# A change to a kernel

A Trainium2 kernel in raw Bass. Each change is traced through the code before it is run; then its result is given, and at the end why.

## The inputs

From the reference program:

~~~python
kernel_name = 'mk_adj_resnorm_d4_adj_512_0ef04c'
~~~

The reference program's inputs, by name, type and shape:

~~~text
x: float32 [128, 64, 512]
adj: float32 [128, 64, 64]
nodemask: bool [128, 64]
L0_gnn_W1: float32 [1024, 512]
L0_gnn_b1: float32 [1024]
L0_gnn_gamma: float32 [1024]
L0_gnn_beta: float32 [1024]
L0_gnn_W2: float32 [512, 1024]
L0_gnn_b2: float32 [512]
L1_gnn_w: float32 [512, 512]
L1_gnn_a: float32 [512]
L2_gnn_W1: float32 [512, 512]
L2_gnn_b1: float32 [512]
L2_gnn_W2: float32 [512, 512]
L2_gnn_b2: float32 [512]
L2_gnn_W3: float32 [512, 512]
L2_gnn_b3: float32 [512]
L3_gnn_W_qkv: float32 [512, 1536]
L3_gnn_W_out: float32 [512, 512]
L3_gnn_b_out: float32 [512]
~~~

## The kernel

This version passes the check below. Parts that the changes do not touch are left out, as marked.

~~~python
import itertools
import math
from contextlib import ExitStack
import concourse.bass as bass
from concourse import mybir
from concourse.alu_op_type import AluOpType as ALU
F32 = mybir.dt.float32
F32R = mybir.dt.float32r
U8 = mybir.dt.uint8
ACT = mybir.ActivationFunctionType
AX = mybir.AxisListType
P = 128
C = 64
D = 512
DH = 1024
# ... lines 16 to 18 left out
KD, KH = D // P, DH // P
# ... lines 20 to 25 left out
def hypergraph_and_pairwise(nc, semaphores, x, adj, W1T, b1, gamma, beta, W2T, b2, w, wT, a, x2, slots, later):
# ... lines 27 to 32 left out
    with ExitStack() as ctx:
        def sb(name, shape, dt=F32):
            return ctx.enter_context(nc.sbuf_tensor(name, shape, dt))
        def sem(name):
            semaphores.append(nc.alloc_semaphore(name))
            return semaphores[-1]
        W1h, W1l = sb("W1h", [P, KD, DH], F32R), sb("W1l", [P, KD, DH], F32R)
        W2h, W2l = sb("W2h", [P, KH, D], F32R), sb("W2l", [P, KH, D], F32R)
        Wh, Wl = sb("Wh", [P, KD, D], F32R), sb("Wl", [P, KD, D], F32R)
        ident = sb("ident", [P, P])
        ones = sb("ones", [P, 2])
        b1_all = sb("b1_all", [P, DH])
        b2_all = sb("b2_all", [P, D])
        v_all = sb("v_all", [P, D])
        wa_all = sb("wa_all", [P, D])
        ubias = sb("ubias", [P, CH, D])
# ... lines 49 to 60 left out
        X = sb("X", [P, CH, D])
# ... lines 62 to 64 left out
        VE, RS, S, RI, CI = range(5)
# ... lines 66 to 68 left out
        ps = [ctx.enter_context(nc.psum_tensor(f"ps{c}", [P, 2, D], F32)) for c in range(CH)]
# ... lines 70 to 72 left out
        psA, psB = [ps[c][:, 0, :] for c in range(CH)], [ps[c][:, 1, :] for c in range(CH)]
        def halves(c):
            return ps[c][:, :, 0:KD * C].rearrange("p g (k j) -> p k g j", k=KD)
        def by_graph(W, c, n=KD):
            return W[:, c, 0:n * P].rearrange("p (k g j) -> p k g j", k=n, g=2)
        consts_ok, ident0, b2_half = sem("consts_ok"), sem("ident0"), sem("b2_half")
        vec_in, split_hi, split_lo, v_ps, v_sb, wa_ps, wa_sb = map(sem, (
            "vec_in", "split_hi", "split_lo", "v_ps", "v_sb", "wa_ps", "wa_sb"))
        load_in = [sem(f"load_in{i}") for i in range(KH // 2 + KD + 2)]
        wT_in = sem("wT_in")
        later_in = sem("later_in")
        adj_in = sem("adj_in")
        x_in = [sem(f"x_in{c}") for c in range(CH)]
        x2_stored = [sem(f"x2_stored{c}") for c in range(CH)]
        (at_ok, ht_ok, cnt_ok, cntm_ok, binv_ok, hb_ok, hn_ok, hw_ok, dn_ok, dmx_ok, drec_ok, din_ok, h_ok,
# ... lines 88 to 90 left out
         af_ok, t3_ps, t3h, ri_ok, t3_sb, y3_ps, z2, bn3, mv3, ve3, rs3, x2_ok) = map(sem, (
# ... lines 92 to 117 left out
        need_W2 = min([i for i, e in enumerate(START) if e[0] in ("u", "y2", "x1")] or [len(START)])
# ... lines 119 to 122 left out
        def _(sp):
# ... lines 124 to 138 left out
            sp.dma_start(b2_all[:, :], b2.partition_broadcast(P)).then_inc(vec_in, 16)
            sp.dma_start(b1_all[:, :], b1.partition_broadcast(P)).then_inc(vec_in, 16)
            for c in range(CH):
                sp.sem_inc(x2_stored[c], 16)
            for n, (src, raw, _, _, _) in enumerate(pieces):
# ... lines 144 to 148 left out
            for n, src in enumerate(later):
                sp.wait_ge(split_lo, n + 1)
                sp.dma_start(two(slots[n]), src).then_inc(later_in, 16)
            def store(t0):
                for c in range(CH):
                    sp.wait_ge(x2_ok, t0 + (c + 1))
                    sp.dma_start(x2[bass.ds(t0 + c, 1)].rearrange("a r d -> (a r) d"), R[:, c, 0:D]).then_inc(x2_stored[c], 16)
# ... lines 156 to 170 left out
        def _(pool):
# ... lines 172 to 178 left out
            pool.tensor_scalar(b2_all[:, :], b2_all[:, :], 0.5, None, ALU.mult).then_inc(b2_half, 1)
            def alone(sem, value):
                pool.wait_ge(consts_ok, 3)
                pool.wait_ge(sem, value)
            def rstd(c, n, mv, ve, eps):
                alone(mv, n[c])
                pool.tensor_scalar(col(c, VE), col(c, MV + 1), eps, None, ALU.add).then_inc(ve, 1)
# ... lines 186 to 192 left out
            def u(c, n):
                pool.wait_ge(tx_ps, n[c])
                pool.wait_ge(bias_ok, n[c])
                pool.tensor_tensor(X[:, c, :], X[:, c, :], ubias[:, c, :], ALU.add).then_inc(u_ok, 1)
# ... lines 197 to 221 left out
        def _(act):
            def evacuate_S(each, curs):
# ... lines 224 to 226 left out
                for g, half in enumerate(halfs):
                    last = act.copy(NX[half, :, C:2 * C], ps[0][half, g, 0:CH * C].rearrange("p (c i) -> p c i", c=CH))
                last.then_inc(S_sb, 1)
            def txe(c, n):
                act.wait_ge(tx_ps, n[c])
                act.copy(by_graph(Th, c), halves(c)).then_inc(t1h, 1)
            def relu(c, n):
                act.wait_ge(b1_A, n[c])
                act.activation(R[:, c, 0:D], R[:, c, 0:D], ACT.Relu).then_inc(r_sbA, 1)
                act.wait_ge(b1_B, n[c])
                act.activation(R[:, c, D:DH], R[:, c, D:DH], ACT.Relu).then_inc(r_sbB, 1)
# ... lines 238 to 240 left out
            def t2e(c, n):
                act.wait_ge(t2_psA, n[c])
                act.copy(by_graph(Th, c, KH)[:, :, 0, :], psA[c].rearrange("p (k j) -> p k j", k=KH)).then_inc(t2hA, 1)
                act.copy(by_graph(Th, c, KH)[:, :, 1, :], psB[c].rearrange("p (k j) -> p k j", k=KH)).then_inc(t2hB, 1)
            def f(c, n):
                act.wait_ge(sb_ps, n[c])
                for g, half in enumerate(halfs):
# ... lines 248 to 251 left out
            def t3e(c, n):
                act.wait_ge(t3_ps, n[c])
                act.copy(by_graph(Th, c), halves(c)).then_inc(t3h, 1)
            def w(i):
                _, raw, hi, _, scaled = pieces[i]
                act.wait_ge(load_in[i], 16)
                if scaled is None:
                    act.copy(hi, raw).then_inc(split_hi, 1)
# ... lines 260 to 264 left out
                if i == first_scaled + scaled_pieces - 1:
                    act.wait_ge(v_ps, scaled_pieces)
                    act.mul(v_all[:, :], psB[CH - 1][:, :], 0.5).then_inc(v_sb, 1)
                    act.wait_ge(wa_ps, 1)
                    act.mul(wa_all[:, :], psB[CH - 1][:, :], 0.125).then_inc(wa_sb, 1)
            def steps(entries, it, reg):
                at, each = counts(it, reg), [reg(it + (a + 1)) for a in (0, 1)]
                for step, c, ahead in entries:
# ... lines 273 to 275 left out
                    if step == "S":
                        evacuate_S(each[ahead], None if entries is START else at[ahead - 1][CH - 1])
# ... lines 278 to 294 left out
        def _(dve):
            def alone(sem, value):
                dve.wait_ge(consts_ok, 3)
                dve.wait_ge(sem, value)
# ... lines 299 to 329 left out
            def txe(c, n):
                dve.wait_ge(t1h, n[c])
                dve.tensor_tensor(by_graph(Tl, c), halves(c), by_graph(Th, c).bitcast(F32), ALU.subtract).then_inc(t1_sb, 1)
            def relu(c, n, stored):
                dve.wait_ge(r_psA, n[c])
                dve.wait_ge(x2_stored[c], stored)
                dve.scalar_tensor_tensor(R[:, c, 0:D], psA[c][:, :], cu(c, DIN), b1_all[:, 0:D], ALU.mult, ALU.add).then_inc(b1_A, 1)
                dve.wait_ge(r_psB, n[c])
                dve.scalar_tensor_tensor(R[:, c, D:DH], psB[c][:, :], cu(c, DIN), b1_all[:, D:DH], ALU.mult, ALU.add).then_inc(b1_B, 1)
            def u(c, n):
                dve.wait_ge(cur_ok, n[c])
                dve.scalar_tensor_tensor(ubias[:, c, :], v_all[:, :], cu(c, G1), b2_all[:, :], ALU.mult, ALU.add).then_inc(bias_ok, 1)
            def st1(c, n):
                dve.wait_ge(r_sbA, n[c])
                dve.bn_stats(col(c, BN, 6), R[:, c, 0:D])
                dve.wait_ge(r_sbB, n[c])
                dve.bn_stats(col(c, BN + 6, 6), R[:, c, D:DH]).then_inc(bn1, 1)
# ... lines 347 to 349 left out
                dve.tensor_scalar(R[:, c, :], R[:, c, :], col(c, MV), None, ALU.subtract).then_inc(rc_ok, 1)
            def t2e(c, n):
                dve.wait_ge(t2hA, n[c])
                dve.tensor_tensor(by_graph(Tl, c, KH)[:, :, 0, :], psA[c].rearrange("p (k j) -> p k j", k=KH),
                                  by_graph(Th, c, KH)[:, :, 0, :].bitcast(F32), ALU.subtract)
                dve.wait_ge(t2hB, n[c])
                dve.tensor_tensor(by_graph(Tl, c, KH)[:, :, 1, :], psB[c].rearrange("p (k j) -> p k j", k=KH),
                                  by_graph(Th, c, KH)[:, :, 1, :].bitcast(F32), ALU.subtract).then_inc(t2_sb, 1)
            def stats(c, n, bn, mv):
                dve.bn_stats(col(c, BN, 6), R[:, c, 0:D]).then_inc(bn, 1)
                alone(bn, n[c])
                dve.bn_aggr(col(c, MV, 2), col(c, BN, 6)).then_inc(mv, 1)
            def z_first(c, n):
                dve.wait_ge(y2_ps, n[c])
                dve.wait_ge(u_ok, n[c])
                dve.scalar_tensor_tensor(R[:, c, 0:D], psA[c][:, :], cu(c, DINH), X[:, c, :], ALU.mult, ALU.add).then_inc(z1, 1)
                dve.wait_ge(z1, n[c])
                stats(c, n, bn2, mv2)
            def x1(c, n):
                dve.wait_ge(rs2, n[c])
                dve.tensor_scalar(R[:, c, D:DH], R[:, c, 0:D], col(c, MV), col(c, RS), ALU.subtract, ALU.mult).then_inc(x1_ok, 1)
                dve.wait_ge(x1_ok, n[c])
                dve.tensor_tensor_reduce(R[:, c, 0:D], R[:, c, D:DH], wa_all[:, :], 1.0, 0.0, ALU.mult, ALU.add,
# ... lines 373 to 378 left out
            def t3e(c, n):
                dve.wait_ge(t3h, n[c])
                for g, half in enumerate(halfs):
# ... lines 382 to 385 left out
                dve.tensor_tensor(by_graph(Tl, c), halves(c), by_graph(Th, c).bitcast(F32), ALU.subtract).then_inc(t3_sb, 1)
            def z_second(c, n, after):
                dve.wait_ge(y3_ps, n[c])
                dve.wait_ge(t3_sb, n[c])
                dve.scalar_tensor_tensor(R[:, c, 0:D], psA[c][:, :], col(c, CI), R[:, c, D:DH], ALU.mult, ALU.add).then_inc(z2, 1)
                dve.wait_ge(z2, after[c])
                stats(c, n, bn3, mv3)
            def x2_norm(c, n):
                dve.wait_ge(rs3, n[c])
                dve.tensor_scalar(R[:, c, 0:D], R[:, c, 0:D], col(c, MV), col(c, RS), ALU.subtract, ALU.mult).then_inc(x2_ok, 1)
            dve.wait_ge(consts_ok, 3)
            def w(i):
# ... lines 398 to 401 left out
                if scaled is None:
                    dve.tensor_tensor(lo, raw, hi.bitcast(F32), ALU.subtract).then_inc(split_lo, 1)
                else:
                    dve.wait_ge(v_ps, i - first_scaled + 1)
                    for k in range(2):
                        last = dve.scalar_tensor_tensor(lo[:, k, :], raw[:, k, :], gam[:, scaled + k:scaled + k + 1],
                                                        hi[:, k, :].bitcast(F32), ALU.mult, ALU.subtract)
# ... lines 409 to 415 left out
            def steps(entries, it, reg):
                at, stored = counts(it, reg), [reg(it * 16 + 16 * (a + 1)) for a in (0, 1)]
                each, loaded = [reg(it + (a + 1)) for a in (0, 1)], [reg(it * (16 * ADJ_LOADS) + 16 * ADJ_LOADS * (a + 1)) for a in (0, 1)]
                for step, c, ahead in entries:
# ... lines 420 to 422 left out
                    if step == "h":
                        h(each[ahead], loaded[ahead], None if entries is START else at[ahead - 1][CH - 1])
# ... lines 425 to 452 left out
        def _(pe):
            pe.wait_ge(consts_ok, 3)
            def alone(sem, value):
                pe.wait_ge(consts_ok, 3)
                pe.wait_ge(sem, value)
            def products(out, terms, start=True):
                for i, (lhsT, rhs) in enumerate(terms):
                    mm = pe.matmul(out, lhsT, rhs, start=start and i == 0, stop=i == len(terms) - 1)
# ... lines 461 to 463 left out
            def adjacency(each, n):
                alone(hb_ok, each)
                pe.wait_ge(z2, n[0])
                for c in range(CH):
                    for g, half in enumerate(halfs):
                        mm = pe.matmul(ps[0][half, g, c * C:(c + 1) * C], HT[half, c, :], HB[half, c, :], start=True, stop=True)
                mm.then_inc(S_ps, 1)
            def mix(c, rows, M, n):
                for k in range(n):
                    for q in (slice(0, C), slice(C, P)):
                        for g, bank in ((slice(0, C), psA[c]), (slice(C, P), psB[c])):
# ... lines 475 to 477 left out
            def project(out, c, k, Rh, Rl):
                terms = []
                for j in range(k):
                    f = slice(j * P, (j + 1) * P)
                    terms += three(Th[:, c, f], Tl[:, c, f], Rh(j), Rl(j))
                return products(out, terms)
# ... lines 484 to 488 left out
            def y1(c, n):
                pe.wait_ge(t1_sb, n[c])
                for half, (ps, ready) in enumerate(((psA, r_psA), (psB, r_psB))):
                    h = slice(half * D, (half + 1) * D)
                    project(ps[c][:, :], c, KD, lambda j: W1h[:, j, h], lambda j: W1l[:, j, h]).then_inc(ready, 1)
# ... lines 494 to 497 left out
            def y2(c, n):
                pe.wait_ge(t2_sb, n[c])
                project(psA[c][:, :], c, KH, lambda j: W2h[:, j, :], lambda j: W2l[:, j, :]).then_inc(y2_ps, 1)
# ... lines 501 to 503 left out
            def t3(c, n):
                alone(af_ok, n[c])
                for g, half in enumerate(halfs):
                    pe.matmul(ps[c][half, g, KD * C:KD * C + 1], Fp[half, c, :], ones[half, 0:1], start=True, stop=True)
                mix(c, R[:, c, D:DH], Fp[:, c, :], KD).then_inc(t3_ps, 1)
            def y3(c, n):
                pe.wait_ge(t3_sb, n[c])
                project(psA[c][:, :], c, KD, lambda j: Wh[:, j, :], lambda j: Wl[:, j, :]).then_inc(y3_ps, 1)
            def w(i):
# ... lines 513 to 515 left out
                if 0 <= v < scaled_pieces:
                    pe.wait_ge(load_in[i], 16)
                    pe.wait_ge(vec_in, 5 * 16)
                    for k in range(2):
                        mm = pe.matmul(psB[CH - 1][:, :], bet[:, 2 * v + k:2 * v + k + 1].to_broadcast([P, P]), pieces[i][1][:, k, :],
                                       start=(v + k == 0), stop=(v == scaled_pieces - 1 and k == 1))
                    mm.then_inc(v_ps, 1)
                if v == scaled_pieces - 1:
                    pe.wait_ge(wT_in, 2 * 16)
                    pe.wait_ge(v_sb, 1)
                    products(psB[CH - 1][:, :], [(a_col[:, k:k + 1].to_broadcast([P, P]), wT_raw[k]) for k in range(KD)]).then_inc(wa_ps, 1)
# ... lines 527 to 542 left out
                    if step == "t2":
                        t2(c, n)
                    if step == "y2":
                        y2(c, n)
                    if step == "sb":
                        sbc(c, n)
                    if step == "t3":
                        t3(c, n)
                    if step == "y3":
                        y3(c, n)
            steps(START, -1, number)
            with pe.Fori(0, iters - 1) as it:
                steps(ORDER, it, pe.to_reg)
            steps(END, iters - 1, number)
HEADS, DHEAD = 8, 64
LA = LD = LG = 0.33
LN_LD = math.log(LD)
SCALE = DHEAD ** -0.5
FLT_MAX = 3.4028234e38
MASKED = 2.0 ** 100
def convolutions_and_attention(nc, semaphores, x2, adj, mask_rows, mask_cols, E, AA, QK, slots, b1, b2, b3, Wqkv, bout, out):
    tiles = x2.shape[0]
    iters = tiles // CH
    out_rows = out.rearrange("(t g) c d -> t (g c) d", g=P // C)
    adj_t = adj.rearrange("(t g) c e -> t c g e", g=P // C)
    adj_b = adj.rearrange("(t g) (a i) (b j) -> g b i t a j", g=P // C, a=2, b=2)
    with ExitStack() as ctx:
        def sb(name, shape, dt=F32):
            return ctx.enter_context(nc.sbuf_tensor(name, shape, dt))
        def sem(name):
            semaphores.append(nc.alloc_semaphore(name))
            return semaphores[-1]
        W1hl, W2hl, W3hl, WO = [(sb(f"hi{i}", [P, KD, D], F32R), sb(f"lo{i}", [P, KD, D], F32R)) for i in range(4)]
        GW = [W1hl, W2hl, W3hl]
        WQh, WQl = sb("WQh", [P, KD, 3, D], F32R), sb("WQl", [P, KD, 3, D], F32R)
# ... lines 578 to 583 stand in the diff
        mrow = sb("mrow", [P, CH, 2, C], U8)
        mcol = sb("mcol", [P, 2, CH], U8)
        mcf = sb("mcf", [P, 2, CH])
        MM, BT = sb("MM", [P, CH, 2, C]), sb("BT", [P, CH, 2, C])
        BS = sb("BS", [P, CH, 2, C])
        Cm = sb("Cm", [P, CH, 2, C])
        X = sb("X2", [P, CH, D])
        H = sb("H", [P, CH, D])
        Th, Tl = sb("T2h", [P, KD, CH * P], F32R), sb("T2l", [P, KD, CH * P], F32R)
        Z = sb("Z", [P, 2, D])
        sm = sb("sm2", [P, CH, 64])
        MC, VE, RS = range(3)
        MV, BN, NMX, NB, SUM, REC, RLA = 4, 8, 16, 24, 32, 40, 48
        def col(c, k, n=1):
            return sm[:, c, k:k + n]
        ps = [ctx.enter_context(nc.psum_tensor(f"qs{c}", [P, 2, D], F32)) for c in range(CH)]
        psA, psB = [ps[c][:, 0, :] for c in range(CH)], [ps[c][:, 1, :] for c in range(CH)]
        def halves(c):
            return ps[c][:, :, 0:KD * C].rearrange("p g (k j) -> p k g j", k=KD)
        def by_graph(W, c):
# ... lines 604 to 616 stand in the diff
         ta_psA, ta_psB, ta_sbA, ta_sbB, av_ps, avh, av_sb, wo_ps, z4, bn4, mv4, ve4, rs4, x4_ok) = map(sem, (
            "at_ok2 mc_ok row_ok mm_ok bs_ok exp_adj bt3 cm2 cm_ok b3_ok bo_ok z3 bn3_2 mv3_2 "
            "ve3_2 rs3_2 x3_ok xp_ps xph xp_sb v_ps2 v_sb2 s_ps sbs_ok max_ok nb_ok ex_ok rec_ok rla_ok soft_ok attn_ok "
            "ta_psA ta_psB ta_sbA ta_sbB av_ps avh av_sb wo_ps z4 bn4 mv4 ve4 rs4 x4_ok").split())
        raw2 = [slot.rearrange("p (k n) -> p k n", k=2) for slot in slots]
        pieces = [(hi[:, k:k + 2, :], lo[:, k:k + 2, :]) for hi, lo in (W1hl, W2hl, W3hl, WO) for k in (0, 2)]
        pieces = [(raw, hi, lo) for raw, (hi, lo) in zip(raw2, pieces)]
        raw_qkv = [W.rearrange(pattern) for W, pattern in ((E[:, 0:2, :, :], "p c h j -> p (c h j)"), (E[:, 2:4, :, :], "p c h j -> p (c h j)"),
                                                           (AA[:, :, :, :], "p c h j -> p (c h j)"), (QK[:, :, :], "p k j -> p (k j)"))]
        raw_qkv = [W[:, 0:3 * D] for W in raw_qkv]
        by_head = [W.rearrange("p (h i d) -> p h i d", i=3, d=DHEAD) for W in raw_qkv]
        qkv_parts = [[W[:, k, :, :].rearrange("p i (h d) -> p h i d", d=DHEAD) for W in (WQh, WQl)] for k in range(KD)]
        ORDER = order(
            "t2.1 x3.0 b3.3 t1.3 g1.2 xp.0 rs3.1 g1.3 g2.1 z3.1 t2.2 t2.3 v.0 x3.1 xp.1 rs3.2 g2.2 bo.0 rs3.3 z3.2 v.1 x3.2 "
            "g2.3 xp.2 z3.3 rs4.0 x3.3 qk.0 xp.3 v.2 v.3 s.0 bo.1 s.1 sm.0 bo.2 sm.1 qk.1 ta.0 rs4.1 ta.1 s.2 av.0 av.1 bo.3 "
            "s.3 wo.0 wo.1 sm.2 z4.0 sm.3 ta.2 x4.0 cm.0+ ta.3 rs4.2 at.0+ av.2 z4.1 t0.0+ av.3 x4.1 wo.2 z4.2 g0.0+ rs4.3 "
            "t0.1+ wo.3 b3.0+ t1.0+ z4.3 x4.2 t0.2+ b3.1+ x4.3 g0.1+ b3.2+ g1.0+ rs3.0+ t1.1+ t0.3+ g0.2+ g0.3+ t1.2+ t2.0+ "
            "g1.1+ g2.0+ z3.0+")
        START, END = [e for e in ORDER if e[2]], [e for e in ORDER if not e[2]]
        def pair_counts(it, reg):
            return [[reg(it * 2 + (a * 2 + p + 1)) for p in range(2)] for a in (0, 1)]
        MASK_LOADS = 2 * CH + 1 + 4
        block = ctx.enter_context(nc.Block())
        @block.sync
        def _(sp):
            def load_blocks(tile):
                for g in range(2):
                    for b in range(2):
                        for c in range(CH):
                            sp.dma_start(AB[g * C + b * C // 2:g * C + (b + 1) * C // 2, c, :].rearrange("p (a j) -> p a j", a=2),
                                         adj_b[g, b, :, bass.ds(tile + c, 1), :, :].rearrange("i t a j -> i (t a) j")).then_inc(blocks_in, 16)
            def load_masks(tile):
                for c in range(CH):
                    for y in range(2):
                        sp.dma_start(A[y * C:(y + 1) * C, c, :, :], adj_t[bass.ds(tile + c, 1)].rearrange("a c g e -> (a c) g e"))\
# ... lines 652 to 660 left out
            for dst, b in ((b1_all, b1), (b2_all, b2), (b3_all, b3), (bout_all, bout)):
                sp.dma_start(dst[:, :], b.partition_broadcast(P)).then_inc(bias_in, 16)
# ... lines 663 to 665 left out
                load_x(c, c)
            load_masks(0)
            for k in range(KD):
                sp.wait_ge(split_lo, (4, 4, 6, 8)[k])
                sp.dma_start(raw_qkv[k], Wqkv[k * P:(k + 1) * P, :]).then_inc(load_in[k], 16)
            for i in range(2):
                sp.sem_inc(out_stored[i], 16)
            def store(c, t0):
                sp.wait_ge(x4_ok, t0 + (c + 1))
                sp.dma_start(out_rows[bass.ds(t0 + c, 1)].rearrange("a r d -> (a r) d"), Z[:, c % 2, :]).then_inc(out_stored[c % 2], 16)
            with sp.Fori(0, iters - 1) as it:
                t0 = sp.snap(it * CH)
                sp.wait_ge(at_ok, sp.snap(it + 1))
                load_blocks(t0 + CH)
                sp.wait_ge(cm_ok, sp.snap(it + 1))
                load_masks(t0 + CH)
                for c in range(CH):
                    sp.wait_ge(z4, sp.snap(t0 + (c + 1)))
                    load_x(c, t0 + (CH + c))
                    if c:
                        store(c - 1, t0)
                store(CH - 1, t0)
            for c in range(CH):
                store(c, (iters - 1) * CH)
            for c in range(CH):
                sp.wait_ge(x_in[c], 16 * iters)
            sp.wait_ge(blocks_in, 16 * 4 * CH * iters)
            sp.wait_ge(masks_in, 16 * MASK_LOADS * iters)
            for i in range(2):
                sp.wait_ge(out_stored[i], 16 * (iters * CH // 2 + 1))
        @block.gpsimd
        def _(pool):
            pool.memset(ident[:, :], 0.0).then_inc(ident0, 1)
            pool.wait_ge(ident0, 1)
            pool.affine_select(out=ident[:, :], in_=ident[:, :], compare_op=ALU.not_equal, fill=1.0, base=0,
# ... lines 701 to 706 stand in the diff
            def rstd(c, n, ve):
                alone(ve, n[c])
                return pool.tensor_tensor(col(c, RS), col(c, VE), mhalf[:, :], ALU.pow)
            def cm(n, loaded):
                alone(masks_in, loaded)
                pool.tensor_copy(mcf[:, :, :], mcol[:, :, :]).then_inc(mc_ok, 1)
                alone(mc_ok, n)
                pool.wait_ge(row_ok, n)
                pool.tensor_tensor(MM[:, :, :, :], MM[:, :, :, :], mcf[:, :, :].rearrange("p g c -> p c g").unsqueeze(3).to_broadcast([P, CH, 2, C]), ALU.mult)\
                    .then_inc(mm_ok, 1)
                pool.tensor_scalar(BT[:, :, :, :], A[:, :, :, :], LG, None, ALU.mult).then_inc(bt3, 1)
                alone(mm_ok, n)
                alone(exp_adj, n)
                pool.tensor_scalar(BS[:, :, :, :], MM[:, :, :, :], MASKED, -MASKED, ALU.mult, ALU.add).then_inc(bs_ok, 1)
                pool.wait_ge(bt3, n)
                pool.tensor_tensor(Cm[:, :, :, :], Cm[:, :, :, :], BT[:, :, :, :], ALU.add).then_inc(cm2, 1)
                pool.wait_ge(cm2, n)
                pool.tensor_tensor(Cm[:, :, :, :], Cm[:, :, :, :], MM[:, :, :, :], ALU.mult).then_inc(cm_ok, 1)
            def steps(entries, it, reg):
                at = counts(it, reg)
                each = [reg(it + (a + 1)) for a in (0, 1)]
                loaded = [reg(it * (16 * MASK_LOADS) + 16 * MASK_LOADS * (a + 1)) for a in (0, 1)]
                for step, c, ahead in entries:
                    n = at[ahead]
                    if step == "cm":
                        cm(each[ahead], loaded[ahead])
                    if step == "rs3":
                        rstd(c, n, ve3).then_inc(rs3, 1)
                    if step == "rs4":
                        rstd(c, n, ve4).then_inc(rs4, 1)
            steps(START, -1, number)
            with pool.Fori(0, iters - 1) as it:
                steps(ORDER, it, pool.to_reg)
            steps(END, iters - 1, number)
        def T(W, c):
            return W[:, :, c * P:(c + 1) * P]
        def by_chunk(ps):
            return ps[:, :].rearrange("p (k j) -> p k j", k=KD)
        def EH(c):
            return E[:, c, 0:HEADS // 2, :].rearrange("p h (g j) -> p (h g) j", g=2)
        def E4(c):
            return E[:, c, 0:HEADS // 2, :].rearrange("p (x n) r -> p x n r", x=2)
        def AV(c):
            return AA[:, c % 2, 0:HEADS // 2, :].rearrange("p h r -> p (h r)")
        def scores(c):
            return ps[c][:, :, 0:2 * P].rearrange("p x (n r) -> p x n r", n=2)
        def over_heads(W, c):
            return W[:, c, :, :].rearrange("p g j -> p (g j)").unsqueeze(1).unsqueeze(1).to_broadcast([P, 2, 2, P])
        def by_pair(ps):
            return ps[:, :].rearrange("p (m j) -> p m j", m=2)
        def bank(p, b):
            return (psA, psB)[b % 2][2 * p + b // 2]
        @block.scalar
        def _(act):
            def steps(entries, it, reg):
                at = counts(it, reg)
                pair, each = pair_counts(it, reg), [reg(it + (a + 1)) for a in (0, 1)]
                loaded = [reg(it * (16 * MASK_LOADS) + 16 * MASK_LOADS * (a + 1)) for a in (0, 1)]
                for step, c, ahead in entries:
                    n = at[ahead]
                    if step in ("t0", "t1", "t2"):
                        i = int(step[1])
                        act.wait_ge(t_ps[i], n[c])
# ... lines 770 to 777 stand in the diff
                            act.wait_ge(attn_ok, at[ahead - 1][CH - 1])
                        act.copy(MM[:, :, :, :], mrow[:, :, :, :]).then_inc(row_ok, 1)
                        act.activation(Cm[:, :, :, :], A[:, :, :, :], ACT.Exp, bias=ln_ld[:, :], scale=-1.0).then_inc(exp_adj, 1)
                    if step == "xp":
                        act.wait_ge(xp_ps, n[c])
                        act.copy(T(Th, c), by_chunk(psA[c])).then_inc(xph, 1)
                    if step == "v":
                        act.wait_ge(v_ps, n[c])
                        act.copy(H[:, c, :], psB[c][:, :]).then_inc(v_sb, 1)
                    if step == "qk":
                        for b in (0, 2):
                            act.wait_ge(qk_ps[b], pair[ahead][c])
                            act.copy(QK[:, 2 * b:2 * b + 2, :], by_pair(bank(c, b))).then_inc(qk_sb[b], 1)
                    if step == "sm":
                        act.wait_ge(nb_ok, n[c])
                        for h in range(HEADS):
                            last = act.activation(EH(c)[:, h, :], EH(c)[:, h, :], ACT.Exp, bias=col(c, NB + h), scale=SCALE,
                                                  accum_out=col(c, SUM + h))
                        last.then_inc(ex_ok, 1)
                    if step == "ta":
                        act.wait_ge(ta_psA, n[c])
                        act.copy(AV(c)[:, 0:2 * P], psA[c][:, 0:2 * P]).then_inc(ta_sbA, 1)
# ... lines 800 to 805 stand in the diff
                act.wait_ge(load_in[k], 16)
                act.copy(qkv_parts[k][0], by_head[k]).then_inc(split_hi, 1)
            steps(START, -1, number)
            with act.Fori(0, iters - 1) as it:
                steps(ORDER, it, act.to_reg)
            steps(END, iters - 1, number)
        @block.vector
# ... lines 813 to 818 stand in the diff
            for k, (hi, lo) in enumerate(qkv_parts):
                dve.wait_ge(split_hi, len(pieces) + k + 1)
                dve.tensor_tensor(lo, by_head[k], hi.bitcast(F32), ALU.subtract).then_inc(split_lo, 1)
            def alone(sem, value):
                dve.wait_ge(consts_ok, 3)
                dve.wait_ge(sem, value)
            def rest(lo, ps, hi):
                return dve.tensor_tensor(lo, ps, hi.bitcast(F32), ALU.subtract)
            def stats(src, c, n, bn, mv, ve):
                dve.bn_stats(col(c, BN, 6), src).then_inc(bn, 1)
                alone(bn, n[c])
                dve.bn_aggr(col(c, MV, 2), col(c, BN, 6)).then_inc(mv, 1)
                alone(mv, n[c])
                dve.tensor_scalar(col(c, VE), col(c, MV + 1), EPS, None, ALU.add).then_inc(ve, 1)
            def steps(entries, it, reg):
                at = counts(it, reg)
                pair, each = pair_counts(it, reg), [reg(it + (a + 1)) for a in (0, 1)]
                stored = [[reg(it * 32 + (32 * a + 16 * (r + 1))) for r in range(2)] for a in (0, 1)]
                blocks = [reg(it * (64 * CH) + 64 * CH * (a + 1)) for a in (0, 1)]
                for step, c, ahead in entries:
                    n = at[ahead]
                    if step == "at":
                        alone(blocks_in, blocks[ahead])
                        if entries is not START:
                            dve.wait_ge(t_ps[2], at[ahead - 1][CH - 1])
                        dve.transpose(AT[:, :, :].rearrange("p c i -> p (c i)"), AB[:, :, :].rearrange("p c i -> p (c i)")).then_inc(at_ok, 1)
                    if step in ("t0", "t1", "t2"):
# ... lines 846 to 855 stand in the diff
                    if step == "bo":
                        dve.wait_ge(xp_ps, n[c])
                        dve.tensor_tensor(X[:, c, :], X[:, c, :], bout_all[:, :], ALU.add).then_inc(bo_ok, 1)
                    if step == "z3":
                        dve.wait_ge(g_ps[2], n[c])
                        dve.wait_ge(b3_ok, n[c])
                        dve.tensor_tensor(X[:, c, :], psB[c][:, :], X[:, c, :], ALU.add).then_inc(z3, 1)
                        dve.wait_ge(z3, n[c])
                        stats(X[:, c, :], c, n, bn3, mv3, ve3)
                    if step == "x3":
                        dve.wait_ge(rs3, n[c])
                        dve.tensor_scalar(X[:, c, :], X[:, c, :], col(c, MV), col(c, RS), ALU.subtract, ALU.mult).then_inc(x3_ok, 1)
                    if step == "xp":
                        dve.wait_ge(xph, n[c])
                        rest(T(Tl, c), by_chunk(psA[c]), T(Th, c)).then_inc(xp_sb, 1)
                    if step == "qk":
                        for b in (1, 3):
                            dve.wait_ge(qk_ps[b], pair[ahead][c])
                            dve.tensor_copy(QK[:, 2 * b:2 * b + 2, :], by_pair(bank(c, b))).then_inc(qk_sb[b], 1)
                    if step == "s":
                        alone(bs_ok, each[ahead])
                        dve.wait_ge(s_ps, n[c])
                        dve.tensor_tensor(E4(c), scores(c), over_heads(BS, c), ALU.add).then_inc(sbs_ok, 1)
                        dve.wait_ge(sbs_ok, n[c])
                        dve.tensor_reduce(col(c, NMX, HEADS), EH(c), AX.X, ALU.max).then_inc(max_ok, 1)
                        dve.wait_ge(max_ok, n[c])
                        dve.tensor_scalar(col(c, NB, HEADS), col(c, NMX, HEADS), -SCALE, None, ALU.mult).then_inc(nb_ok, 1)
                    if step == "sm":
                        dve.wait_ge(ex_ok, n[c])
                        dve.reciprocal(col(c, REC, HEADS), col(c, SUM, HEADS)).then_inc(rec_ok, 1)
                        dve.wait_ge(rec_ok, n[c])
                        dve.tensor_scalar(col(c, RLA, HEADS), col(c, REC, HEADS), LA, None, ALU.mult).then_inc(rla_ok, 1)
                        dve.wait_ge(rla_ok, n[c])
                        dve.tensor_tensor(EH(c), EH(c), col(c, RLA, HEADS).unsqueeze(2).to_broadcast([P, HEADS, C]), ALU.mult)\
                            .then_inc(soft_ok, 1)
                        dve.wait_ge(soft_ok, n[c])
                        dve.wait_ge(cm_ok, each[ahead])
                        dve.tensor_tensor(E4(c), E4(c), over_heads(Cm, c), ALU.add).then_inc(attn_ok, 1)
                    if step == "ta":
                        dve.wait_ge(ta_psB, n[c])
                        dve.tensor_copy(AV(c)[:, 2 * P:4 * P], psB[c][:, 0:2 * P]).then_inc(ta_sbB, 1)
                    if step == "av":
                        dve.wait_ge(avh, n[c])
                        rest(by_graph(Tl, c), halves(c), by_graph(Th, c)).then_inc(av_sb, 1)
                    if step == "z4":
                        dve.wait_ge(wo_ps, n[c])
                        dve.wait_ge(bo_ok, n[c])
                        dve.wait_ge(out_stored[c % 2], stored[ahead][c // 2])
                        dve.tensor_tensor(Z[:, c % 2, :], psA[c][:, :], X[:, c, :], ALU.add).then_inc(z4, 1)
                        dve.wait_ge(z4, n[c])
                        stats(Z[:, c % 2, :], c, n, bn4, mv4, ve4)
                    if step == "x4":
                        dve.wait_ge(rs4, n[c])
                        dve.tensor_scalar(Z[:, c % 2, :], Z[:, c % 2, :], col(c, MV), col(c, RS), ALU.subtract, ALU.mult)\
                            .then_inc(x4_ok, 1)
            steps(START, -1, number)
            with dve.Fori(0, iters - 1) as it:
                steps(ORDER, it, dve.to_reg)
            steps(END, iters - 1, number)
        @block.tensor
        def _(pe):
            pe.wait_ge(consts_ok, 3)
            def alone(sem, value):
                pe.wait_ge(consts_ok, 3)
                pe.wait_ge(sem, value)
            def products(out, terms):
                for i, (lhsT, rhs) in enumerate(terms):
                    mm = pe.matmul(out, lhsT, rhs, start=i == 0, stop=i == len(terms) - 1)
# ... lines 924 to 931 stand in the diff
            def steps(entries, it, reg):
                at = counts(it, reg)
                pair, x_loaded = pair_counts(it, reg), [reg(it * 16 + 16 * (a + 1)) for a in (0, 1)]
                each = [reg(it + (a + 1)) for a in (0, 1)]
                for step, c, ahead in entries:
                    n = at[ahead]
                    if step in ("t0", "t1", "t2"):
                        i = int(step[1])
                        if i == 0:
                            alone(at_ok, each[ahead])
                            pe.wait_ge(x_in[c], x_loaded[ahead])
                        else:
                            alone(g_sb[i - 1], n[c])
                        rows = (H if i else X)[:, c, :]
                        for k in range(KD):
                            for q in (slice(0, C), slice(C, P)):
                                for g, half in ((slice(0, C), psA[c]), (slice(C, P), psB[c])):
                                    mm = pe.matmul(half[q, k * C:(k + 1) * C], rows[g, k * P + q.start:k * P + q.stop], AT[g, c, :],
                                                   start=True, stop=True)
                        mm.then_inc(t_ps[i], 1)
# ... lines 952 to 958 stand in the diff
                            mm = pe.transpose(psA[c][:, k * P:(k + 1) * P], X[:, c, k * P:(k + 1) * P], ident[:, :])
                        mm.then_inc(xp_ps, 1)
                    if step == "v":
                        pe.wait_ge(xp_sb, n[c])
                        project(psB[c][:, :], c, (WQh[:, :, 2, :], WQl[:, :, 2, :])).then_inc(v_ps, 1)
                    if step == "qk":
                        pe.wait_ge(v_sb, n[2 * c + 1])
                        cols = slice(2 * c * P, (2 * c + 2) * P)
                        for b in range(4):
                            for m in range(2):
                                i, f = divmod((2 * b + m) * P, D)
                                terms = []
                                for k in range(KD):
                                    terms += three(WQh[:, k, i, f:f + P], WQl[:, k, i, f:f + P], Th[:, k, cols], Tl[:, k, cols])
                                mm = products(bank(c, b)[:, m * 2 * P:(m + 1) * 2 * P], terms)
                            mm.then_inc(qk_ps[b], 1)
                    if step == "s":
                        for b in range(4):
                            alone(qk_sb[b], pair[ahead][c // 2])
                        for n_, g, y, x in itertools.product(range(2), repeat=4):
                            m, rows_g = 2 * n_ + y, slice((c % 2 * 2 + g) * C, (c % 2 * 2 + g + 1) * C)
                            mm = pe.matmul(ps[c][y * C:(y + 1) * C, x, (n_ * 2 + g) * C:(n_ * 2 + g + 1) * C],
                                           QK[x * C:(x + 1) * C, m, rows_g], QK[x * C:(x + 1) * C, KD + m, rows_g], start=True, stop=True)
                        mm.then_inc(s_ps, 1)
                    if step == "ta":
                        pe.wait_ge(attn_ok, n[c])
                        for x, ready in enumerate((ta_psA, ta_psB)):
                            for n_ in range(2):
                                mm = pe.transpose(ps[c][:, x, n_ * P:(n_ + 1) * P], E[:, c, x * 2 + n_, :], ident[:, :])
                            mm.then_inc(ready, 1)
                    if step == "av":
                        alone(ta_sbA, n[c])
                        pe.wait_ge(ta_sbB, n[c])
                        for n_, y, g, x in itertools.product(range(2), repeat=4):
                            h, rows_g = 4 * n_ + 2 * y + x, slice(g * C, (g + 1) * C)
                            mm = pe.matmul(ps[c][x * C:(x + 1) * C, g, (2 * n_ + y) * C:(2 * n_ + y + 1) * C],
                                           H[rows_g, c, h * DHEAD:(h + 1) * DHEAD],
                                           AA[rows_g, c % 2, x * 2 + n_, y * C:(y + 1) * C], start=True, stop=True)
                        mm.then_inc(av_ps, 1)
                    if step == "wo":
# ... lines 999 to 1004 stand in the diff
            steps(END, iters - 1, number)
def kernel(**inputs):
    import numpy as np
    import concourse.bacc as bacc
    from concourse.bass_utils import run_bass_kernel_spmd
    nc = bacc.Bacc("TRN2", target_bir_lowering=False, num_devices=1)
    given = {k: np.asarray(v) for k, v in inputs.items()}
    n, c, d = given["x"].shape
    tiles = n * c // P
    mask = given["nodemask"].reshape(tiles, P)
    arrays = {
        "x": given["x"], "adj": given["adj"], "mask_rows": mask, "mask_cols": mask.T,
        "L0_W1T": given["L0_gnn_W1"].T, "L0_b1": given["L0_gnn_b1"], "L0_gamma": given["L0_gnn_gamma"],
        "L0_beta": given["L0_gnn_beta"], "L0_W2T": given["L0_gnn_W2"].T, "L0_b2": given["L0_gnn_b2"],
        "L1_w": given["L1_gnn_w"], "L1_wT": given["L1_gnn_w"].T, "L1_a": given["L1_gnn_a"],
        "L2_W1": given["L2_gnn_W1"], "L2_b1": given["L2_gnn_b1"], "L2_W2": given["L2_gnn_W2"], "L2_b2": given["L2_gnn_b2"],
        "L2_W3": given["L2_gnn_W3"], "L2_b3": given["L2_gnn_b3"],
        "L3_Wqkv": given["L3_gnn_W_qkv"], "L3_Wout": given["L3_gnn_W_out"], "L3_bout": given["L3_gnn_b_out"],
    }
    arrays = {k: np.ascontiguousarray(v) for k, v in arrays.items()}
    ap = {k: nc.dram_tensor("in_" + k, v.shape, mybir.dt.from_np(v.dtype), kind="ExternalInput").ap() for k, v in arrays.items()}
    out = nc.dram_tensor("out", (n, c, d), F32, kind="ExternalOutput").ap()
    x2 = nc.dram_tensor("x2", (tiles, P, d), F32, kind="Internal").ap()
    later = ("L2_W1", "L2_W2", "L2_W3", "L3_Wout")
    with ExitStack() as ctx:
        E = ctx.enter_context(nc.sbuf_tensor("E", [P, CH, HEADS, P], F32))
        AA = ctx.enter_context(nc.sbuf_tensor("AA", [P, 2, HEADS, P], F32))
        QK = ctx.enter_context(nc.sbuf_tensor("QK", [P, 2 * KD, 2 * P], F32))
        slots = ([E[:, i, :, :].rearrange("p h j -> p (h j)") for i in range(CH)]
                 + [AA[:, i, :, :].rearrange("p h j -> p (h j)") for i in range(2)]
                 + [QK[:, i * KD:(i + 1) * KD, :].rearrange("p k j -> p (k j)") for i in range(2)])
        semaphores = []
        hypergraph_and_pairwise(nc, semaphores, ap["x"], ap["adj"], ap["L0_W1T"], ap["L0_b1"], ap["L0_gamma"], ap["L0_beta"],
                                ap["L0_W2T"], ap["L0_b2"], ap["L1_w"], ap["L1_wT"], ap["L1_a"], x2, slots,
# ... lines 1039 to 1045 left out
~~~

## The check

Each version is built for the chip and then run in the instruction-level simulator with its race detector on. The run must end, and the outputs must be finite and agree with the reference within bounds. A version can fail by a data race, a semaphore race, a deadlock, NaN or inf, wrong values, a read of memory that it has not written, or a refusal by the build. The simulator fills memory that was never written with NaN and refuses most reads of bytes that still belong to an earlier tile.

## Change 1, to the kernel above

~~~diff
--- before.py
+++ after.py
@@ -578,6 +578,8 @@
         ident = sb("ident2", [P, P])
         b1_all, b2_all, b3_all, bout_all = (sb(f"bias{i}_all", [P, D]) for i in range(4))
         mhalf = sb("mhalf2", [P, 1])
+        first_rows, pick = sb("first_rows", [P, P]), sb("pick", [P, P], F32R)
+        brow = [sb(f"brow{i}", [P, D], F32R) for i in range(2)]
         ln_ld = sb("ln_ld", [P, 1])
         A = sb("A2", [P, CH, 2, C])
         AB, AT = sb("AB", [P, CH, C]), sb("AT", [P, CH, C])
@@ -604,13 +606,13 @@
             return W[:, :, c * P:(c + 1) * P].rearrange("p k (g j) -> p k g j", g=2)
         consts_ok, ident0, blocks0, bias_in, split_hi, split_lo = map(sem, (
             "consts_ok2", "ident02", "blocks0", "bias_in", "split_hi2", "split_lo2"))
+        rows0, rows_ok, pick_ok, brow_hi, brow_ok = map(sem, ("rows0", "rows_ok", "pick_ok", "brow_hi", "brow_ok"))
         load_in = [sem(f"load2_in{i}") for i in range(KD)]
         blocks_in = sem("blocks_in")
         masks_in = sem("masks_in")
         x_in = [sem(f"x2_in{c}") for c in range(CH)]
         out_stored = [sem(f"out_stored{i}") for i in range(2)]
         qk_ps, qk_sb = ([sem(f"{n}{b}") for b in range(4)] for n in ("qk_ps", "qk_sb"))
-        b_ok = [sem(f"b_ok{i}") for i in range(2)]
         t_ps, th, t_sb, g_ps, g_sb = ([sem(f"{n}{i}") for i in range(3)] for n in ("t_ps", "th", "t_sb", "g_ps", "g_sb"))
         (at_ok, mc_ok, row_ok, mm_ok, bs_ok, exp_adj, bt3, cm2, cm_ok, b3_ok, bo_ok, z3, bn3, mv3,
          ve3, rs3, x3_ok, xp_ps, xph, xp_sb, v_ps, v_sb, s_ps, sbs_ok, max_ok, nb_ok, ex_ok, rec_ok, rla_ok, soft_ok, attn_ok,
@@ -701,6 +703,10 @@
                                pattern=[[-1, P]], channel_multiplier=1).then_inc(consts_ok, 1)
             pool.memset(mhalf[:, :], -0.5).then_inc(consts_ok, 1)
             pool.memset(ln_ld[:, :], LN_LD).then_inc(consts_ok, 1)
+            pool.memset(first_rows[:, :], 0.0).then_inc(rows0, 1)
+            pool.wait_ge(rows0, 1)
+            pool.memset(first_rows[0:1, :], 1.0).then_inc(rows_ok, 1)
+            pool.memset(first_rows[C:C + 1, :], 1.0).then_inc(rows_ok, 1)
             def alone(sem, value):
                 pool.wait_ge(consts_ok, 3)
                 pool.wait_ge(sem, value)
@@ -770,8 +776,8 @@
                         act.copy(by_graph(Th, c), halves(c)).then_inc(th[i], 1)
                     if step in ("g0", "g1"):
                         i = int(step[1])
-                        act.wait_ge(b_ok[i], n[c])
-                        act.activation(H[:, c, :], H[:, c, :], ACT.Relu).then_inc(g_sb[i], 1)
+                        act.wait_ge(g_ps[i], n[c])
+                        act.activation(H[:, c, :], psB[c][:, :], ACT.Relu).then_inc(g_sb[i], 1)
                     if step == "cm":
                         act.wait_ge(masks_in, loaded[ahead])
                         if entries is not START:
@@ -800,6 +806,11 @@
                     if step == "av":
                         act.wait_ge(av_ps, n[c])
                         act.copy(by_graph(Th, c), halves(c)).then_inc(avh, 1)
+            act.wait_ge(rows_ok, 2)
+            act.copy(pick[:, :], first_rows[:, :]).then_inc(pick_ok, 1)
+            act.wait_ge(bias_in, 4 * 16)
+            for row, raw_row in zip(brow, (b1_all, b2_all)):
+                act.copy(row[:, :], raw_row[:, :]).then_inc(brow_hi, 1)
             for raw_piece, hi, _ in pieces:
                 act.copy(hi, raw_piece).then_inc(split_hi, 1)
             for k in range(KD):
@@ -813,6 +824,9 @@
         def _(dve):
             dve.wait_ge(consts_ok, 3)
             dve.wait_ge(bias_in, 4 * 16)
+            for n, (row, raw_row) in enumerate(zip(brow, (b1_all, b2_all))):
+                dve.wait_ge(brow_hi, n + 1)
+                dve.tensor_tensor(row[C:P, :], raw_row[C:P, :], row[C:P, :].bitcast(F32), ALU.subtract).then_inc(brow_ok, 1)
             for n, (raw_piece, hi, lo) in enumerate(pieces):
                 dve.wait_ge(split_hi, n + 1)
                 dve.tensor_tensor(lo, raw_piece, hi.bitcast(F32), ALU.subtract).then_inc(split_lo, 1)
@@ -846,10 +860,6 @@
                         i = int(step[1])
                         dve.wait_ge(th[i], n[c])
                         rest(by_graph(Tl, c), halves(c), by_graph(Th, c)).then_inc(t_sb[i], 1)
-                    if step in ("g0", "g1"):
-                        i = int(step[1])
-                        dve.wait_ge(g_ps[i], n[c])
-                        dve.tensor_tensor(H[:, c, :], psB[c][:, :], (b1_all, b2_all)[i][:, :], ALU.add).then_inc(b_ok[i], 1)
                     if step == "b3":
                         dve.wait_ge(t_ps[0], n[c])
                         dve.tensor_tensor(X[:, c, :], X[:, c, :], b3_all[:, :], ALU.add).then_inc(b3_ok, 1)
@@ -924,8 +934,8 @@
                 return mm
             def three(lh, ll, rh, rl):
                 return [(lh, rh), (lh, rl), (ll, rh)]
-            def project(out, c, W):
-                terms = []
+            def project(out, c, W, row=None):
+                terms = [] if row is None else [(pick[:, :], row[:, :])]
                 for k in range(KD):
                     terms += three(T(Th, c)[:, k, :], T(Tl, c)[:, k, :], W[0][:, k, :], W[1][:, k, :])
                 return products(out, terms)
@@ -952,7 +962,7 @@
                     if step in ("g0", "g1", "g2"):
                         i = int(step[1])
                         pe.wait_ge(t_sb[i], n[c])
-                        project(psB[c][:, :], c, GW[i]).then_inc(g_ps[i], 1)
+                        project(psB[c][:, :], c, GW[i], (brow + [None])[i]).then_inc(g_ps[i], 1)
                     if step == "xp":
                         pe.wait_ge(x3_ok, n[c])
                         for k in range(KD):
@@ -999,6 +1009,8 @@
                         pe.wait_ge(av_sb, n[c])
                         project(psA[c][:, :], c, WO).then_inc(wo_ps, 1)
             pe.wait_ge(split_lo, len(pieces) + KD)
+            pe.wait_ge(pick_ok, 1)
+            pe.wait_ge(brow_ok, 2)
             steps(START, -1, number)
             with pe.Fori(0, iters - 1) as it:
                 steps(ORDER, it, pe.to_reg)
~~~

### Trace

1. The hunks, in order.
- New SBUF tensors: `first_rows` [128,128] F32, `pick` [128,128] F32R, `brow[0..1]` [128,512] F32R.
- New semaphores `rows0, rows_ok, pick_ok, brow_hi, brow_ok`; `b_ok[0..1]` removed.
- Pool: memset `first_rows` to 0, wait `rows0`, memset partitions 0 and 64 to 1.0 on `rows_ok`.
- ACT g0/g1: waits `g_ps[i]`, Relu from `psB[c]` into `H[:, c, :]`.
- ACT prologue: copy `first_rows` to `pick`, copy `b1_all`, `b2_all` to `brow`.
- DVE prologue: `row[C:P]` = raw − hi, in place, on `brow_ok`.
- DVE g0/g1 block removed.
- PE `project` gains a first term `(pick, row)` for g0, g1.
- PE prologue waits `pick_ok` 1, `brow_ok` 2.

2. Arithmetic. `matmul(out, pick, row)` gives out[m, n] = Σ_k pick[k, m]·row[k, n]. `pick` has rows 0 and 64 all ones, the others zero, so out[m, n] = row[0, n] + row[64, n]. Row 0 holds hi = F32R rounding of the bias, and row 64 holds raw − hi after the DVE step. The biases come from `b.partition_broadcast(P)`, so partition 64 holds the same bias. The sum is the bias up to the rounding of lo. The values 1.0 and 0.0 are exact. Could zero times NaN enter? ACT writes `row[:, :]` on all 128 partitions from a fully loaded `b1_all`, so every partition is finite. Index: `(brow + [None])[i]` gives brow0 for g0, brow1 for g1 and None for g2, which matches the old `(b1_all, b2_all)[i]`; b3 is still added by the `b3` step.

3. Accumulation flags. `products` sets `start=i == 0`. The bias term is now term 0 and writes all 128 partitions × 512 columns of `psB[c]`, one bank. The 12 later terms have start False and add. By the Trainium skill, "PSUM — Partial Sum Buffer", the first matmul clears the bank's written-bits and sets those of its output, and later matmuls add where they are set. The group is therefore bias + T·W.

4. Pool memsets. `pool.wait_ge(rows0, 1)` stands between the zero fill and the two row fills, so the write-after-write is ordered. The two row fills touch partitions 0 and 64, which are disjoint. Start partitions 0 and 64 are quadrant starts. `rows_ok` reaches 2 only with both increments; `act.wait_ge(rows_ok, 2)` needs both, so only one set of increments meets it. `consts_ok` still gets 3 increments. These lines run once, outside the loop.

5. ACT prologue. `pick` is read by PE after `pe.wait_ge(pick_ok, 1)`. `bias_in` gets four DMA increments of 16; ACT waits for the full 64, so no partial count passes. `brow_hi` is incremented twice, both times by ACT; DVE waits 1 then 2. The Trainium skill, "PSUM — Partial Sum Buffer", states that the ScalarE queue is strict FIFO. The copies `act.copy(hi, raw_piece).then_inc(split_hi, 1)` with waits `n + 1` have this same single-producer shape, and the new counts are met only by the copy of row n or a later one in that FIFO.

6. Deadlock in the prologue? ACT waits for Pool's memsets, which depend only on `ident0` and `rows0`, and for bias DMAs, which SP issues before `sp.wait_ge(split_lo, ...)`. Lines 652 to 660 before those DMAs are left out. DVE already waits `bias_in` 64 ahead of every `split_lo` increment, so in the passing version those DMAs cannot depend on the splits. DVE waits `brow_hi` 1, 2, both reached. PE waits `brow_ok` 2, incremented twice. No cycle forms.

7. DVE in place. `tensor_tensor(row[C:P], raw_row[C:P], row[C:P].bitcast(F32))`: both inputs and the output start at partition 64, the same quadrant, so neither the build rule on start partitions nor the hang condition of the Trainium skill, "VectorE: DVE Perf Modes", applies. The output pattern equals the input pattern exactly. ACT's write of `row` precedes it through `brow_hi`. ACT and DVE only read `b1_all`. The output is F32R, produced by a compute engine as the `lo` pieces are. PE reads after `brow_ok` 2, which also implies both ACT copies finished.

8. Relu from PSUM: who else touches the bank of `psB[c]`? Earlier readers are the t-step: ACT copies `halves(c)`, then `th[i]`; DVE `rest` reads, then `t_sb[i]`; PE waits `t_sb[i]`, writes `psB[c]`, increments `g_ps[i]` on the last matmul; ACT waits `g_ps[i]` n[c]. The next writer is t(i+1), behind `alone(g_sb[i - 1], n[c])`, and `g_sb` is now incremented by the instruction that reads PSUM. The next DVE access to `ps[c]` is behind `th[i+1]`. Each chunk has its own two banks. No overlap remains.

9. Write of `H[:, c, :]` against earlier readers. For g1, the readers are t1's matmuls, which precede g1's matmuls on PE and end before `t_ps[1]`; the chain t_ps → th → t_sb → g_ps[1] covers them. For g0 of the next trip, the readers are `av.c`; in ORDER `av.0` precedes `g0.0+`, `av.1` precedes `g0.1+`, and `av.3` precedes `g0.2+` and `g0.3+`. ACT itself waited `av_ps` n[c] in its `av` step before that point. The earlier write by ACT's `v` step is covered by `v_sb`, PE's `qk`, and later PE increments up to `g_ps[0]`. The old writer on DVE waited on the same `g_ps[i]`.

10. Counts. `g_ps[i]` gets one increment per chunk per trip. The order of g0 is 0+,1+,2+,3+; the order of g1 is 0+,1+ and then 2,3 in the next trip. With CH = 4, START waits g0 at 1..4 and g1 at 1,2; trip 0 waits g1 at 3,4, then g0 at 5..8; END waits g1 up to 4·iters. These are the values DVE used before. `counts` is left out.

11. Waits lost with the DVE block: `g_ps[i]` on DVE, and `b_ok` on ACT. What followed them on DVE? `b3` waits `t_ps[0]` itself, which also covers `x_in`. t1 and t2 wait `th[i]` n[c], which comes after g(i−1).c finished reading `Th/Tl` through `g_sb`. `z3` waits `g_ps[2]`. `at` waits `t_ps[2]`. ACT lost knowledge of DVE progress through `b_ok`: its writes of `Th` follow `t_ps`, `xp_ps` or `av_ps`, and its `cm` write follows `attn_ok`. `g_ps[i]` still implies DVE's `t_sb[i]`. Removing a DVE stage removes edges only, and ACT's new wait was implied by the old one, so no cycle is added.

12. Space. Growth is 512 + 512 + 2·2048 = 5120 bytes per partition. With CH = 4: weights 65536 + 49152; ident 512, biases 8192; A, MM, BT, BS, Cm 10240; AB/AT 2048; masks about 600; X, H, Th, Tl 32768; Z 4096; sm 1024; E, AA, QK 32768. The total is about 207000, and about 212100 after the change. With about 212,800 bytes usable, the exact sum is: 114688 + 512 + 8192 + 8 + 10240 + 2048 + 552 + 32768 + 4096 + 1024 + 32768 = 206896; plus 5120 = 212016. That leaves about 800 bytes, and padding of the tiny tensors costs under 200. It fits narrowly. Semaphores grow by a net 3.

13. Weighing. No certain fault was found. The largest risk is the narrow SBUF margin, followed by the single-partition memsets. The riskiest new access is ACT's read of `psB[c]`, closed by `act.wait_ge(g_ps[i], n[c])` before it and `alone(g_sb[i - 1], n[c])` after it. The forecast is a pass.

Verdict before the run: it passes the check (chance of passing: 77 in 100).

### Result

The version failed with a data race.

~~~text
RaceCondition: Serialization hazard (Pool instruction with Q7 core 0 writing SBUF partitions 64-79 then Pool instruction with Q7 core 4 writing SBUF partitions 64-79): the earlier instruction is Pool instruction #529 and engine Pool is only synchronized with Pool instructions through #527 when the current instruction issues; two Q7 cores both reading, or both writing, the same 16 SBUF partitions at the same time can corrupt data and hang the Pool engine (seen on trn2 hardware). Make the Pool engine wait for the earlier instruction's completion before it issues the current one.
Earlier instruction:
I-2809 :  PL Memset out=[dt.float32@first_rows_set+8192:[[128, 1], [1, 128]]] mode=Const constant=1065353216  update:S[rows_ok]++1
Current instruction:
I-2812 :  PL TensorCopy wait:S[masks_in]>=208 out=[dt.float32@mcf_set:[[8, 128], [1, 8]]] in=[dt.uint8@mcol_set:[[8, 128], [1, 8]]]  update:S[mc_ok]++1
~~~

## Trying a fix

The message pairs the second row fill, `pool.memset(first_rows[C:C + 1, :], 1.0)`, Pool #529, with the `TensorCopy` into `mcf` that opens `cm`. Q7 cores are counted from the operand's start partition, so the fill at partition 64 runs on core 0. The copy covers 128 partitions from 0, so its core 4 writes partitions 64-79. The copy waits only for `masks_in` at 208, and Pool knows its own progress only through #527. Change 1 set this off: it waits for `rows0` between the zero fill and the row fills, but Pool waits for nothing after them; `act.wait_ge(rows_ok, 2)` holds only ACT. Different tensors do not help, since the hazard goes by partitions. A repair can make Pool wait for that fill before its next instruction. A wait for `rows_ok` at 2 directly after the fills covers every later Pool step, once, outside the loop. The other printed Pool instructions of this block start at partition 0.

~~~diff
--- before.py
+++ after.py
@@ -708,4 +708,5 @@
             pool.memset(first_rows[0:1, :], 1.0).then_inc(rows_ok, 1)
             pool.memset(first_rows[C:C + 1, :], 1.0).then_inc(rows_ok, 1)
+            pool.wait_ge(rows_ok, 2)
             def alone(sem, value):
                 pool.wait_ge(consts_ok, 3)
~~~

`rows_ok` gets exactly two increments, both from Pool instructions issued before the new wait, so the count is reached without another engine and no cycle forms. It counts both fills, so #529 is complete before the copy into `mcf` or any `rstd` issues. No space or semaphore is added, and ACT's wait is unchanged. The remaining risk is a fault that the first message hid, mainly around the Relu that reads `psB[c]` and writes `H`; the traced waits cover it. A pass is likely. Chance of passing: 90 in 100.

The patched version passed the check.

The pass confirms that Pool's missing wait was the fault and that no second one lay behind it under this check; the patched version was not run on a chip. The wait is a real order and cures the fault, keeping the whole change. "The copy waits only for `masks_in` at 208" and "Pool waits for nothing after them" are false: `alone` also runs `pool.wait_ge(consts_ok, 3)` there, though neither fill increments `consts_ok`.

## Why change 1 failed

The rule that decides comes from the message: two Q7 cores must not both write, or both read, the same 16 partitions at once. The Trainium skill, "GPSIMD Engine Reference", agrees that consecutive Pool instructions are no barrier between cores. Before the change, `pool.wait_ge(consts_ok, 3)` in `alone`, with the wait on `ident0`, covered every earlier Pool write printed in this block. The message reports corruption and hangs seen on trn2.

The trace in hindsight. Step 4 went wrong. It closed on "The two row fills touch partitions 0 and 64, which are disjoint" and "These lines run once, outside the loop", checking the fills against each other and against ACT, never against the next Pool instruction. The printed code showed the gap: the row fills increment `rows_ok`, `alone` waits `consts_ok` 3, and the first Pool step of START is `cm.0+`. Step 13 named "the single-partition memsets" as a risk without following it to that step, and it was wrong to call ACT's read of `psB[c]` the riskiest new access: that read is ordered, and the unordered pair was the fill at partition 64 and the copy into `mcf`.

Step 12's sums 206896 and 212016 recount with CH = 4.

To carry over. When a change adds a Pool instruction on a partition range that starts above 0, check the next Pool instruction that reads or writes those partitions, whatever the tensor, and confirm that Pool itself waits for the new instruction's completion; a wait on another engine alone does not cover it.
